# A change to a kernel

A Trainium2 kernel in raw Bass. Each change is traced through the code before it is run; then its result is given, and at the end why.

## The inputs

From the reference program:

~~~python
kernel_name = 'mk_gnn_resnorm_d4_gnn_r16_5b4d64'
~~~

The reference program's inputs, by name, type and shape:

~~~text
x: float32 [3125, 256]
src: int32 [100000]
dst: int32 [100000]
edge_attr_4: float32 [100000, 4]
edge_attr_8: float32 [100000, 8]
edge_weight: float32 [100000]
node_vec: float32 [3125]
L0_gnn_Wq: float32 [256, 256]
L0_gnn_bq: float32 [256]
L0_gnn_Wk: float32 [256, 256]
L0_gnn_bk: float32 [256]
L0_gnn_Wv: float32 [256, 256]
L0_gnn_bv: float32 [256]
L0_gnn_Wt: float32 [2, 8]
L0_gnn_bt: float32 [8]
L0_gnn_Wo: float32 [256, 256]
L0_gnn_bo: float32 [256]
L1_gnn_w1_s: float32 [64, 64]
L1_gnn_w1_v: float32 [64, 64]
L1_gnn_wsc_s: float32 [64, 64]
L1_gnn_wsc_v: float32 [64, 64]
L1_gnn_w2_s: float32 [128, 64]
L1_gnn_w2_v: float32 [128, 64]
L1_gnn_fc_w1: float32 [8, 64]
L1_gnn_fc_w2: float32 [64, 64]
L1_gnn_fc_w3: float32 [64, 256]
L1_gnn_g_s: float32 [64]
L1_gnn_g_v: float32 [64]
L2_gnn_Wq: float32 [256, 256]
L2_gnn_bq: float32 [256]
L2_gnn_Wk: float32 [256, 256]
L2_gnn_bk: float32 [256]
L2_gnn_Wv: float32 [256, 256]
L2_gnn_bv: float32 [256]
L2_gnn_Wo: float32 [256, 256]
L2_gnn_bo: float32 [256]
L3_gnn_W1: float32 [256, 256]
L3_gnn_b1: float32 [256]
L3_gnn_W2: float32 [256, 256]
L3_gnn_b2: float32 [256]
~~~

## The kernel

This version passes the check below. Parts that the changes do not touch are left out, as marked.

~~~python
from contextlib import ExitStack
import numpy as np
import concourse.bass as bass
from concourse import mybir
F32 = mybir.dt.float32
I32 = mybir.dt.int32
BF16 = mybir.dt.bfloat16
ALU = mybir.AluOpType
ACT = mybir.ActivationFunctionType
AX = mybir.AxisListType
P = 128
N_NODES = 3125
N_EDGES = 100000
D = 256
H = 8
# ... lines 16 to 19 left out
EC = 784
E_PAD = P * EC
NT = (N_NODES + P - 1) // P
LAST = N_NODES - (NT - 1) * P
NB = NT + 1
PAD_KEY = NB * P - 1
Q = 4
ME = Q * P
NM = (E_PAD + NB * (ME - 1)) // ME
U = 4
NM += -NM % U
NMA = NM + 6
# ... lines 32 to 35 left out
    def __init__(self, i, off, before=0, per=U):
        self.i, self.off, self.before, self.per = i, off, before, per
# ... lines 38 to 44 left out
class Chain:
    def __init__(self, engine, sem):
        self.e, self.sem, self.n, self.i, self.per, self.at = engine, sem, 0, 0, 0, 0
# ... lines 48 to 51 left out
    def wait(self, n=None):
        self.e.wait_ge(self.sem, self.i * self.per + (self.n if n is None else n))
    def enter(self, i, per):
        self.i, self.per, self.at = i, per, self.n
    def leave(self, times):
        assert self.n - self.at == self.per, (self.n - self.at, self.per)
        self.n = self.at + self.per * times
        self.i = self.per = 0
def top(ap):
    return ap.bitcast(BF16)[..., 1::2]
def bcast(ap, axis, shape):
    return ap.unsqueeze(axis).to_broadcast(shape)
def gnn_kernel(nc, io, out):
    ctx = ExitStack()
    with ctx:
        def sb(name, shape, dt=F32):
            return ctx.enter_context(nc.sbuf_tensor(name, shape, dt))
        def sem(name):
            return ctx.enter_context(nc.semaphore(name))
        def dram(name, shape, dt=F32):
            return nc.dram_tensor(name, shape, dt, kind="Internal").ap()
        WD, WS = 3, 16
        TT = NMA * Q
        recs = {"d": dram("rec_d", [P * TT, WD]), "s": dram("rec_s", [P * TT, WS])}
# ... lines 76 to 79 left out
        iota = sb("iota", [P, P])
        iota26 = sb("iota26", [P, NB])
        pcol = sb("pcol", [P, 1])
        ident = sb("ident", [P, P])
        ones = sb("ones", [P, P])
        x_sb = sb("x_sb", [P, NB, D])
        qz = sb("qz", [P, NB, D])
# ... lines 87 to 89 left out
        jmap = {"d": sb("jmap_d", [1, NMA], I32), "s": sb("jmap_s", [1, NMA], I32)}
        deg = sb("deg", [P, NB])
        rec = {"d": sb("rec_sb_d", [P, U, Q, WD + 1]), "s": sb("rec_sb_s", [P, U, Q, WS])}
        all_d = sb("all_d", [P, TT, WD])
        gat = sb("gat", [P, U, Q, 2 * D])
        oh = sb("oh", [P, U, Q, P])
        big = sb("big", [P, 4 * Q * D])
        work = sb("work", [P, 2432])
        tri = work[:, 0:P]
        small = sb("small", [P, 640])
        wts = sb("wts", [P, 3 * 2 * D])
        rows = sb("rows", [P, 3 * D])
        by_src = sb("by_src", [P, 3, EC + EC // (NM // U)])
        ps = ctx.enter_context(nc.psum_tensor("ps", [P, 8, 512], F32))
        sems = {}
        credits = []
        def S(name):
            if name not in sems:
                sems[name] = sem(name)
            return sems[name]
        T = nc.tensor
        V = nc.vector
        A = nc.scalar
        G = nc.gpsimd
        s_bar = sem("s_bar")
        the_vchain = Chain(None, S("c_vector"))
        def vchain(e):
            the_vchain.e = e
            return the_vchain
        bars = [0]
        programs = {k: [] for k in ("sync", "gpsimd", "scalar", "vector", "tensor")}
        def phase(**fns):
            bars[0] += 1
            meet = 5 * bars[0]
            for name, todo in programs.items():
                todo.append((fns.get(name), meet))
        ai = acc_raw[:, :, :].rearrange("p a b -> p (a b)")
        FREE = {"at": 0}
        def scratch(cols, dt=F32, shape=None):
            at = FREE["at"]
            FREE["at"] += cols
            assert FREE["at"] <= NB * (AC + D), FREE["at"]
            v = ai[:, at:at + cols]
            return v if dt == F32 else v.bitcast(dt)
# ... lines 134 to 195 stand in the diff
            G.iota(iota26[:, :], [[1, NB]], base=0, channel_multiplier=0,
                   allow_small_or_imprecise_dtypes=True).then_inc(S("s_iota"), 1)
            G.iota(pcol[:, :], [[1, 1]], base=0, channel_multiplier=1,
# ... lines 199 to 215 stand in the diff
                c(V.tensor_scalar(tmp_i, key_i, 7, None, ALU.arith_shift_right))
# ... lines 217 to 285 stand in the diff
            rr = ring[:, 0:2 * RH * WD].rearrange("p (h t w) -> p h t w", h=2, t=RH)
            pos_i = slots["d"]
            parts = ((0, idxs["d"]), (1, rels["d"]), (2, ew))
            def fill_ring(e):
                e.wait_ge(S("s_pos_d"), 1)
                def turn(i, at_i):
                    for h in range(2):
                        if at_i is not None:
                            e.wait_ge(slot_of[h], at_i * (16 * RH) + 16 * RH)
                        at = i * (2 * RH) + h * RH
                        for w, col in parts:
                            o = rr[:, h, :, w]
                            if w == 0:
                                o = o.bitcast(I32)
                            A.activation(o, col[:, bass.ds(at, RH)], ACT.Copy).then_inc(S("s_ring_d"), 1)
                        A.activation(pring[:, h * RH:(h + 1) * RH], pos_i[:, bass.ds(at, RH)], ACT.Copy)\
                            .then_inc(S("s_ring_d"), 1)
                turn(0, None)
                with e.Fori(0, EC // (2 * RH) - 1) as i:
# ... lines 305 to 310 stand in the diff
                        e.sem_inc(S("s_gp"), 1)
                        for t in range(RH):
                            e.indirect_dma_start(
                                out=recs["d"], out_offset=bass.IndirectOffsetOnAxis(
                                    ap=pring[:, h * RH + t:h * RH + t + 1], axis=0),
                                in_=rr[:, h, t, :], in_offset=None).then_inc(slot_of[h], 16)
                for h in range(2):
                    e.wait_ge(slot_of[h], 16 * RH * (EC // (2 * RH)))
            return fill_ring, scatter
        def write_by_src():
            group = EC // (NM // U) // 2
            assert group * 2 * (NM // U) == EC and 2 * group * WS <= 2 * D
            put = [S(f"s_put_s{g}") for g in range(2)]
            filled = [S(f"s_ring_s{g}") for g in range(2)]
            came = [S(f"s_attr_s{g}") for g in range(2)]
            rr = wts[:, 0:2 * group * WS].rearrange("p (g t w) -> p g t w", g=2, t=group)
            pr = rows[:, 128:128 + 2 * group].bitcast(I32)
            n = 16 * group
            def attrs(e, i, g, turn=None):
                if turn is not None:
                    e.wait_ge(put[g], turn * n + n)
                e.dma_start(rr[:, g, :, :], io["edge_attrs"][:, bass.ds(i, group), :]).then_inc(came[g], 16)
            def fill(e, i, g, turn=None):
                e.wait_ge(came[g], 16 if turn is None else turn * 16 + 32)
                for w in range(2):
                    A.activation(rr[:, g, :, w], by_src[:, w, bass.ds(i, group)], ACT.Copy)
                A.activation(pr[:, g * group:(g + 1) * group], by_src[:, 2, bass.ds(i, group)].bitcast(I32), ACT.Copy)\
                    .then_inc(filled[g], 1)
            def ahead(fn):
                def go(e, i, u):
                    if u >= 2:
                        g = u - 2
                        at = e.snap(i * (2 * group) + (2 + g) * group)
                        fn(e, at, g, i)
                return go
            def write(e, i, u):
# ... lines 347 to 349 left out
                e.sem_inc(S("s_gp"), 1)
# ... lines 351 to 358 left out
            def first(fn):
                return lambda e: [fn(e, g * group, g) for g in range(2)]
            return dict(sync=(first(attrs), ahead(attrs), lambda e: [e.wait_ge(came[g], 16 * (NM // U + 1)) for g in range(2)]),
                        scalar=(first(fill), ahead(fill), None),
                        gpsimd=(None, write, written))
        oh_wide = gat[0:1, :, :, :].rearrange("p a b c -> p (a b c)")
        def first_projection():
# ... lines 366 to 369 left out
            xt = work[:, 1024:2048].rearrange("p (u c) -> p u c", u=2)
            kv = big[:, 0:1024].rearrange("p (u c) -> p u c", u=2)
            table = kv0.rearrange("(j p) c -> j p c", p=P)
            def sync(e):
                for n, x in enumerate("qkv"):
                    e.dma_start(w[:, :, n * D:(n + 1) * D],
                                io[f"L0_gnn_W{x}"].rearrange("(c p) n -> p c n", p=P)).then_inc(s_w, 16)
                    e.dma_start(rows[:, n * D:(n + 1) * D],
                                io[f"L0_gnn_b{x}"].partition_broadcast(P)).then_inc(s_w, 16)
# ... lines 379 to 383 left out
            def tensor(e):
                e.wait_ge(s_go, 1)
                e.wait_ge(s_w, 16 * 6)
                def turn(j):
                    if j >= 2:
                        e.wait_ge(s_xt, j - 1)
                    for c in range(2):
                        last = T.transpose(ps[:, j % 2, c * P:(c + 1) * P], x_sb[:, j, c * P:(c + 1) * P], ident[:, :])
                    last.then_inc(s_turn, 1)
                turn(0)
                for j in range(NB):
                    if j + 1 < NB:
                        turn(j + 1)
                    e.wait_ge(s_xt, j + 1)
                    if j >= 2:
                        e.wait_ge(s_kv, j - 1)
                    for c in range(2):
                        T.matmul(ps[:, 2 + 2 * (j % 2), 0:D], xt[:, j % 2, c * P:(c + 1) * P], w[:, c, 0:D],
                                 start=(c == 0), stop=(c == 1))
                    for c in range(2):
                        last = T.matmul(ps[:, 3 + 2 * (j % 2), :], xt[:, j % 2, c * P:(c + 1) * P], w[:, c, D:3 * D],
                                        start=(c == 0), stop=(c == 1))
# ... lines 406 to 411 stand in the diff
                    e.wait_ge(s_turn, j + 1)
                    if j >= 2:
                        e.wait_ge(s_mm, j - 1)
                    V.tensor_copy(xt[:, j % 2, 0:D], ps[:, j % 2, 0:D]).then_inc(s_xt, 1)
                turned(0)
                for j in range(NB):
                    if j + 1 < NB:
                        turned(j + 1)
                    e.wait_ge(s_mm, j + 1)
                    if j >= 2:
                        e.wait_ge(s_out[j % 2], 16 * (j // 2))
                    V.tensor_tensor(qz[:, j, :], ps[:, 2 + 2 * (j % 2), 0:D], rows[:, 0:D], ALU.add).then_inc(s_qz, 1)
                    V.tensor_tensor(kv[:, j % 2, :], ps[:, 3 + 2 * (j % 2), :], rows[:, D:3 * D], ALU.add)\
# ... lines 425 to 432 stand in the diff
        def both(*fns):
            return lambda e: [fn(e) for fn in fns]
        phase(sync=both(load, project0["sync"]), vector=both(place, project0["vector"]),
              tensor=both(totals, project0["tensor"]), scalar=fill_ring, gpsimd=scatter)
        xs = work[:, 0:1024].rearrange("p (u c) -> p u c", u=2)
        xt = work[:, 1024:2048].rearrange("p (u c) -> p u c", u=2)
        stage = big[:, 0:1024].rearrange("p (u c) -> p u c", u=2)
        def stages(tag, *names, credit=CREDIT):
            made = {}
            for n in names:
                made[n] = sem(f"{tag}_{n}")
                credits.append((made[n], credit))
            return made
        def row_bcast(src):
            return src.partition_broadcast(P)
        tile_sems = stages("tile", "copy", "turn", "xt", "mm", "evac")
        s_w = sem("tile_w")
        s_out = [sem(f"tile_out{u}") for u in range(2)]
        credits += [(one, 1) for one in s_out]
        s_ready = sem("tile_ready")
        rounds = {"all": 0, "out": 0, "loads": 0}
        def project(tag, n_chunks, zin, loads, groups, evac, out_dma=None, prepare=None, prep_ws=None):
# ... lines 455 to 462 left out
            def load(e):
                for dst_ap, src_ap in loads:
                    e.dma_start(dst_ap, src_ap).then_inc(s_w, 16)
                if out_dma is not None:
                    with e.Fori(0, NB // 2) as i:
                        for u in range(2):
                            m = Macro(i, u, before, 2)
                            at = e.snap(m.index())
                            e.wait_ge(s["evac"], m.done())
                            out_dma(e, at, stage[:, u, :]).then_inc(s_out[u], 16)
                    for u in range(2):
                        e.wait_ge(s_out[u], 8 * (NB + kept) + 1)
            def copies(e):
                e.wait_ge(s_ready, ready)
                with e.Fori(0, NB // 2) as i:
                    for u in range(2):
                        m = Macro(i, u, before, 2)
                        e.wait_ge(s["turn"], m.done(2))
                        G.tensor_copy(xs[:, u, 0:wide], zin[:, bass.ds(m.index(), 1), 0:wide])\
                            .then_inc(s["copy"], 1)
            def tensor(e):
                e.wait_ge(s_w, loaded)
                e.wait_ge(s_ready, ready)
                with e.Fori(0, NB // 2) as i:
                    for u in range(2):
# ... lines 488 to 490 left out
                        for c in range(n_chunks):
                            last = T.transpose(ps[:, u, c * P:(c + 1) * P], xs[:, u, c * P:(c + 1) * P],
                                               ident[:, :])
                        last.then_inc(s["turn"], 1)
                        e.wait_ge(s["xt"], m.done())
                        e.wait_ge(s["evac"], m.done(2))
                        for b, c0, c1, terms in groups:
                            for n, (c, w) in enumerate(terms):
                                last = T.matmul(ps[:, 2 + 2 * u + b, c0:c1], xt[:, u, c * P:(c + 1) * P], w,
                                                start=(n == 0), stop=(n == len(terms) - 1))
                        last.then_inc(s["mm"], 1)
            def scalar(e):
                with e.Fori(0, NB // 2) as i:
                    for u in range(2):
# ... lines 505 to 507 left out
                        A.activation(xt[:, u, 0:wide], ps[:, u, 0:wide], ACT.Copy).then_inc(s["xt"], 1)
            def vector(e):
# ... lines 510 to 516 left out
                e.sem_inc(s_ready, 1)
                with e.Fori(0, NB // 2) as i:
                    for u in range(2):
# ... lines 520 to 523 left out
                        evac(e, m, ps[:, 2 + 2 * u:4 + 2 * u, :], stage[:, u, :]).then_inc(s["evac"], 1)
            phase(sync=load, gpsimd=copies, tensor=tensor, scalar=scalar, vector=vector)
        def store_rows(table, width):
            def go(e, m, src):
                t = table.rearrange("(j p) c -> j p c", p=P)
                return e.dma_start(t[bass.ds(m, 1)].rearrange("a p c -> p (a c)"), src[:, 0:width])
            return go
        junk = acc_raw[:, :, 0:D]
        def rstd(e, c, s_act, n, stat, scale, tmp):
            c(V.tensor_scalar(tmp, stat, scale, LN_EPS, ALU.mult, ALU.add))
            c.wait()
            e.sem_inc(s_act[0], 1)
# ... lines 536 to 538 left out
        def layernorm(tag, before=None, after=None, roots=()):
            s_act = (sem(f"{tag}_go"), sem(f"{tag}_root"))
            mean = small[:, 0:NB]
            var = small[:, 32:32 + NB]
            tmp = small[:, 64:64 + NB]
            todo = list(roots) + [tmp]
            def vector(e):
# ... lines 546 to 549 left out
                x = x_sb[:, :, :]
                c(V.tensor_reduce(mean, x, AX.X, ALU.add))
# ... lines 552 to 554 left out
                c(V.tensor_tensor(x, x, bcast(mean, 2, [P, NB, D]), ALU.subtract))
# ... lines 556 to 558 left out
                c(V.tensor_reduce(var, junk, AX.X, ALU.add))
                c.wait()
                rstd(e, c, s_act, n + 1, var, 1.0 / D, tmp)
                c(V.tensor_tensor(x, x, bcast(var, 2, [P, NB, D]), ALU.mult))
# ... lines 563 to 570 left out
        def macro_loops(ahead, first, body, after=None, start=0, side=None):
            def go(e):
                for m in range(ahead):
                    first(e, Macro(0, m))
# ... lines 575 to 578 left out
                with e.Fori(0, NM // U) as i:
# ... lines 580 to 588 left out
        iota4 = bcast(iota[:, :], 1, [P, Q, P])
        def attention(L, k, table):
            timed = L == 0
            only = ("ln", "mt", "dg", "mb", "td", "tx", "warm") if timed else ("s3", "st", "sp", "me")
            s = stages(f"a{L}", "rec", "oh", "tr", "oht", "qx", "prod", "mq", "f", "ef", "p", "pv", "sum", "flush", *only)
# ... lines 594 to 606 left out
            prod = big[:, 0:Q * D].rearrange("p (q c) -> p q c", q=Q)
            pvb = big[:, Q * D:Q * D + 2 * Q * AC].rearrange("p (u q c) -> p u q c", u=2, q=Q)
            col = lambda a, n: small[:, a:a + n]
# ... lines 610 to 635 left out
            def record(e, m):
                at = e.snap(m.index() * Q)
# ... lines 638 to 646 left out
            def sync_a(e, m):
                at = e.snap(m.index())
                e.wait_ge(s["prod"], m.done(U))
                e.dma_start(r_sb[:, m.u, :, :].rearrange("p q w -> p (q w)"),
                            r[bass.ds(at, 1)].rearrange("a p c -> p (a c)")).then_inc(s_rec[m.u], 16)
            def sync(e):
                if timed:
# ... lines 654 to 656 left out
                    for q in range(Q):
                        e.dma_start(bt4[:, q * H:(q + 1) * H], row_bcast(io["L0_gnn_bt"])).then_inc(S("s_wt"), 16)
                    e.dma_start(deg[:, :], io["node_vec"]).then_inc(S("s_wt"), 16)
# ... lines 660 to 665 left out
            def pool_a(e, m):
                have_record(e, m)
                e.wait_ge(s["pv"], m.done(U))
                e.sem_inc(S("s_gp"), 1)
# ... lines 670 to 684 left out
            def transposes(e, m):
                e.wait_ge(s["oh"], m.done())
                e.wait_ge(s["oht"], m.done(1))
                for q in range(Q):
                    last = T.transpose(turned[:, q * P:(q + 1) * P], top(oh[:, m.u, q, :]), identb)
                last.then_inc(s["tr"], 1)
            def queries(e, m, some=range(Q), j=None):
# ... lines 692 to 695 left out
                for q in some:
                    to = psQ[m.v][:, q * D:(q + 1) * D]
                    if timed:
                        last = T.matmul(to, oht[:, m.v, q * P:(q + 1) * P], qz[:, bass.ds(j, 1), :],
# ... lines 700 to 704 left out
                    last = T.matmul(to, o, top(qz[:, bass.ds(j, 1), :]), start=False, stop=True)
                if some[-1] == Q - 1:
                    last.then_inc(s["qx"], 1)
            def node_times(e, m):
# ... lines 709 to 712 left out
                for q in range(Q):
                    last = T.matmul(times[:, q, :], top(oht[:, m.v, q * P:(q + 1) * P]), tp[:, bass.ds(j, 1), :],
                                    start=True, stop=True)
                last.then_inc(s["tx"], 1)
            def maxima(e, m, z=None, ahead=None):
                if timed:
                    e.wait_ge(s["mq"], m.done())
                    T.transpose(bank7[0:H, 16:16 + P], mq, ident[:, :]).then_inc(s["mt"], 1)
# ... lines 721 to 723 left out
                    T.matmul(bank7[:, 144:144 + H], ones[0:H, :], dg, start=True, stop=True).then_inc(s["mb"], 1)
                else:
                    j = bucket(e, ahead)
                    e.wait_ge(s["s3"], m.done())
                    T.transpose(bank7[0:96, 192:256].bitcast(BF16), s3, identb).then_inc(s["st"], 1)
# ... lines 729 to 735 left out
                    for q in range(Q):
                        last = T.matmul(bank7[:, 152 + q * H:160 + q * H], oht[:, m.v, q * P:(q + 1) * P], mn,
                                        start=True, stop=True)
                    last.then_inc(s["me"], 1)
            def sums(e, m, some=range(Q)):
# ... lines 741 to 744 left out
                for q in some:
                    last = T.matmul(psO[m.v], oh[:, m.u, q, :], pvb[:, m.v, q, :], start=(q == 0), stop=(q == Q - 1))
                if some[-1] == Q - 1:
                    last.then_inc(s["sum"], 1)
            def node_scores(h, b, v):
# ... lines 750 to 753 left out
                T.matmul(ps[:, b, :], bigI, nh[v], start=False, stop=True).then_inc(s_hm, 1)
# ... lines 755 to 794 left out
            def preload(e, m):
                e.wait_ge(s["warm"], m.done(1))
                A.activation(warm, ones[:, 0:1], ACT.Exp).then_inc(s["warm"], 1)
# ... lines 798 to 834 left out
            def one_hot(e, m, q):
# ... lines 836 to 839 left out
                if q == Q - 1:
                    ins.then_inc(s["oh"], 1)
# ... lines 842 to 866 left out
            def score_timed(c, e, a, z, nxt, b, y):
# ... lines 868 to 885 left out
                V.tensor_reduce(mq, sc.rearrange("p (q h) -> p h q", q=Q), AX.X, ALU.max).then_inc(s["mq"], 1)
# ... lines 887 to 896 left out
                V.tensor_scalar(dg, ident[0:H, 0:H], mr, None, ALU.mult).then_inc(s["dg"], 1)
# ... lines 898 to 911 left out
            def score_plain(c, e, a, _z, nxt, _b, y):
# ... lines 913 to 928 left out
                V.tensor_tensor(s3[:, 64:96], r1, s3[:, 32:64], ALU.subtract).then_inc(s["s3"], 1)
# ... lines 930 to 967 left out
            def dve(e):
# ... lines 969 to 979 left out
                if timed:
                    e.sem_inc(S("c_nv"), 1)
# ... lines 982 to 996 left out
                e.sem_inc(s_go, 1)
# ... lines 998 to 1008 left out
                first = cc.n
# ... lines 1010 to 1048 left out
        def softmax_over_edges():
# ... lines 1050 to 1053 left out
            part = small[:, 8:16]
            rz = small[:, 16:24]
            def vector(e):
# ... lines 1057 to 1059 left out
                V.tensor_tensor(Fv, m_run[:, 0:NT, :], bcast(gmax, 1, [P, NT, H]), ALU.subtract).then_inc(S("n0_f"), 1)
# ... lines 1061 to 1063 left out
                V.tensor_reduce(part, den.rearrange("p j h -> p h j"), AX.X, ALU.add).then_inc(S("n0_f"), 1)
# ... lines 1065 to 1077 left out
            def tensor(e):
                e.wait_ge(S("n0_f"), 2)
                T.matmul(ps[:, 7, 0:H], ones[:, :], part, start=True, stop=True).then_inc(S("n0_z"), 1)
# ... lines 1081 to 1085 left out
        phase(vector=v_ln, scalar=a_ln)
        INV_SQRT3 = 3.0 ** -0.5
        y_scale = MUL ** -0.5
        def layer1():
# ... lines 1090 to 1124 left out
            at = work[0:Q * WS, 0:P]
# ... lines 1126 to 1138 left out
            def sync_a(e, m):
# ... lines 1140 to 1142 left out
                e.dma_start(r_sb[:, m.u, :, :].rearrange("p q w -> p (q w)"),
                            r[bass.ds(i, 1)].rearrange("a p c -> p (a c)")).then_inc(s_rec[m.u], 16)
            def sync(e):
                e.wait_ge(S("e1_go"), 1)
                for q in range(Q):
                    half, t = q // 2 * MUL, q % 2
                    e.dma_start(fc1[t][WS * q + 6:WS * q + 14, half:half + MUL], io["L1_gnn_fc_w1"]).then_inc(S("e1_fc"), 16)
                for half in (0, MUL):
                    e.dma_start(fc2[half:half + MUL, half:half + MUL], io["L1_gnn_fc_w2"]).then_inc(S("e1_fc"), 16)
                    e.dma_start(fc3[half:half + MUL, :], io["L1_gnn_fc_w3"]).then_inc(S("e1_fc"), 16)
                macro_loops(3, sync_a, lambda e, M: sync_a(e, M(3)))(e)
            def pool_a(e, m):
                e.wait_ge(s_rec[m.u], m.turns(16))
                e.wait_ge(s["msg"], m.done(U))
                e.sem_inc(S("s_gp"), 1)
# ... lines 1158 to 1162 left out
            def transposes(e, m):
                e.wait_ge(s_rec[m.u], m.turns(16))
                e.wait_ge(s["g2"], m.done(1))
                e.sem_inc(S("s_pe"), 1)
                T.transpose(ps[0:Q * WS, 0, 0:P], r_sb[:, m.u, :, :].rearrange("p q w -> p (q w)"), ident[:, :])                    .then_inc(s["tr"], 1)
            def layer_1(e, m):
                e.wait_ge(s["at"], m.done())
                e.wait_ge(s["g1"], m.done(1))
                for t in range(2):
                    last = T.matmul(ps[:, 1, t * P:(t + 1) * P], fc1[t], at, start=True, stop=True)
                last.then_inc(s["h1"], 1)
            def layer_2(e, m):
                e.wait_ge(s["g1"], m.done())
                e.wait_ge(s["g2"], m.done(1))
                e.sem_inc(S("s_pe"), 1)
                T.matmul(ps[:, 0, 0:2 * P], fc2, h1, start=True, stop=True).then_inc(s["h2"], 1)
            def layer_3(e, m):
                e.wait_ge(s["g2"], m.done())
                e.wait_ge(s["wr"], m.done(1))
                for t in range(2):
                    for half in (0, MUL):
                        q = half // MUL * 2 + t
                        last = T.matmul(psW[:, q].rearrange("p k n -> p (k n)"),
                                        h2[half:half + MUL, t * P:(t + 1) * P], fc3[half:half + MUL, :],
                                        start=True, stop=True)
                last.then_inc(s["w"], 1)
            def sums(e, m, q):
                if q == 0:
                    e.wait_ge(s["oh"], m.done())
# ... lines 1192 to 1215 left out
            def act(e, m):
                e.wait_ge(s["tr"], m.done())
                e.wait_ge(s["h1"], m.done(1))
                A.activation(at, ps[0:Q * WS, 0, 0:P], ACT.Copy).then_inc(s["at"], 1)
                e.wait_ge(s["h1"], m.done())
                e.wait_ge(s["h2"], m.done(1))
                A.activation(h1, ps[:, 1, 0:2 * P], ACT.Silu, scale=8.0 ** -0.5).then_inc(s["g1"], 1)
                e.wait_ge(s["h2"], m.done())
                e.wait_ge(s["w"], m.done(1))
                A.activation(h2, ps[:, 0, 0:2 * P], ACT.Silu, scale=MUL ** -0.5).then_inc(s["g2"], 1)
                e.wait_ge(s["w"], m.done())
                e.wait_ge(s["wr"], m.done(1))
                for q in range(Q):
                    last = A.activation(wac[:, q], psW[:, q, 0:3:2, :], ACT.Copy, scale=r_sb[:, m.u, q, 2:3])
                last.then_inc(s["wac"], 1)
            def one_hot(e, m, q):
# ... lines 1232 to 1235 left out
                if q == Q - 1:
                    ins.then_inc(s["oh"], 1)
# ... lines 1238 to 1264 left out
            def add_sums(c, e, m):
# ... lines 1266 to 1270 left out
                V.tensor_tensor(aj, aj, ps[:, 5 + m.v, :], ALU.add).then_inc(s["flush"], 1)
            def dve(e):
# ... lines 1273 to 1277 left out
                e.sem_inc(S("e1_go"), 1)
# ... lines 1279 to 1296 left out
            def scale(e):
# ... lines 1298 to 1300 left out
                e.sem_inc(s_act[0], 1)
# ... lines 1302 to 1369 left out
        def layer3():
# ... lines 1371 to 1374 left out
            def record(e, m):
                at = e.snap(m.index() * Q)
                e.wait_ge(s["sum"], m.done(U))
                A.activation(r_sb[:, m.u, :, 0:WD], all_d[:, bass.ds(at, Q), :], ACT.Copy).then_inc(s["rec"], 1)
            def sync(e):
                e.dma_start(x3.rearrange("(j p) c -> p j c", p=P), x_sb[:, :, :]).then_inc(S("e3_x"), 16)
                e.wait_ge(S("e3_x"), 16)
            def pool_a(e, m):
                e.wait_ge(s["rec"], m.done())
                e.wait_ge(s["sum"], m.done(U))
                e.sem_inc(S("s_gp"), 1)
# ... lines 1386 to 1393 left out
            def pe(e, m):
                e.wait_ge(s["oh"], m.done())
                e.wait_ge(s_gat[m.u], m.turns(64))
                e.wait_ge(s["flush"], m.done(2))
                for q in range(Q):
                    last = T.matmul(ps[:, 5 + m.v, 0:D], oh[:, m.u, q, :], gat[:, m.u, q, 0:D],
                                    start=(q == 0), stop=(q == Q - 1))
                last.then_inc(s["sum"], 1)
            def tensor(e):
                macro_loops(0, None, lambda e, M: pe(e, M(0)))(e)
            def dve_a(e, m):
                e.wait_ge(s["rec"], m.done())
                e.wait_ge(s["sum"], m.done(U))
                for q in range(Q):
                    last = V.tensor_scalar(oh[:, m.u, q, :], iota[:, :], r_sb[:, m.u, q, 1:2],
                                           r_sb[:, m.u, q, 2:3], ALU.is_equal, ALU.mult)
                last.then_inc(s["oh"], 1)
            def dve_b(e, m):
# ... lines 1412 to 1415 left out
                V.tensor_tensor(aj, aj, ps[:, 5 + m.v, 0:D], ALU.add).then_inc(s["flush"], 1)
# ... lines 1417 to 1439 left out
            def normalize(e, c, s_act):
# ... lines 1441 to 1448 left out
                e.sem_inc(s_act[0], 1)
# ... lines 1450 to 1461 left out
            def store(e):
                e.dma_start(out[0:(NT - 1) * P, :].rearrange("(j p) d -> p j d", p=P), x_sb[:, 0:NT - 1, :])\
                    .then_inc(S("s_out"), 16)
                e.dma_start(out[(NT - 1) * P:N_NODES, :], x_sb[0:LAST, NT - 1, :]).then_inc(S("s_out"), 16)
# ... lines 1466 to 1470 left out
        def run(e, todo):
            for fn, meet in todo:
                if fn:
                    fn(e)
                e.drain().then_inc(s_bar, 1)
                e.wait_ge(s_bar, meet)
        @block.sync
        def _(e):
            for counter, start in credits:
                e.sem_inc(counter, start)
            run(e, programs["sync"])
        @block.gpsimd
        def _(e):
            run(e, programs["gpsimd"])
        @block.scalar
        def _(e):
            run(e, programs["scalar"])
        @block.vector
        def _(e):
            run(e, programs["vector"])
        @block.tensor
        def _(e):
# ... lines 1493 to 1516 left out
def kernel(**inputs):
# ... lines 1518 to 1521 left out
    io = {name[3:]: nc.dram_tensor(name, a.shape, mybir.dt.from_np(a.dtype), kind="ExternalInput").ap()
# ... lines 1523 to 1526 left out
~~~

## The check

Each version is built for the chip and then run in the instruction-level simulator with its race detector on. The run must end, and the outputs must be finite and agree with the reference within bounds. A version can fail by a data race, a semaphore race, a deadlock, NaN or inf, wrong values, a read of memory that it has not written, or a refusal by the build. The simulator fills memory that was never written with NaN and refuses most reads of bytes that still belong to an earlier tile.

## Change 1, to the kernel above

~~~diff
--- before.py
+++ after.py
@@ -134,62 +134,71 @@
         key_i = scratch(EC, I32)
         tmp_i = scratch(EC, I32)
         bkt = scratch(EC)
+        pos = scratch(EC)
         rels = {"d": scratch(EC), "s": by_src[:, 1, 0:EC]}
         idxs = {"d": scratch(EC, I32), "s": by_src[:, 0, 0:EC].bitcast(I32)}
-        mask = qz[:, :, :].rearrange("p a b -> p (a b)")[:, 0:EC]
-        scan = qz[:, :, :].rearrange("p a b -> p (a b)")[:, EC:2 * EC]
-        pos = qz[:, :, :].rearrange("p a b -> p (a b)")[:, 2 * EC:3 * EC]
-        zero = qz[:, :, :].rearrange("p a b -> p (a b)")[:, 3 * EC:4 * EC]
         slots = {"d": scratch(EC, I32), "s": by_src[:, 2, 0:EC].bitcast(I32)}
         ew = scratch(EC)
-        cnt = small[:, 0:NB]
-        tot = small[:, 32:32 + NB]
-        tot_i = small[:, 64:64 + NB].bitcast(I32)
-        mac = small[:, 96:96 + NB]
-        inc = small[:, 128:128 + NB]
-        offs = small[:, 160:160 + NB]
-        zero26 = small[:, 192:192 + NB]
+        HE = EC // 2
+        many = qz[:, :, :].rearrange("p a b -> p (a b)")
+        in_bucket = [(many[:, b * HE:(b + 1) * HE] if b < 16 else big[:, (b - 16) * HE:(b - 15) * HE]).bitcast(BF16)
+                     for b in range(NB)]
+        room = gat[:, :, :, :].rearrange("p a b c -> p (a b c)")
+        FR = NMA
+        assert (NMA * ME // P) % FR == 0
+        FILLS = NMA * ME // P // FR
+        fills = {"d": room[:, 0:FR * WD], "s": room[:, FR * WD:FR * (WD + WS)]}
+        zero = room[0:NB, 6000:6000 + HE]
+        parts = room[0:96, 6400:6400 + HE].bitcast(BF16)
+        place_i = room[0:NB, 6800:6800 + EC].bitcast(I32)
+        part_i = room[0:NB, 7584:7584 + 600].bitcast(I32)
+        upto = work[0:NB, 128:128 + EC]
+        first = work[0:NB, 912:912 + EC]
+        tot = small[0:NB, 0:1]
+        tot_i = small[0:NB, 1:2].bitcast(I32)
+        mac = small[0:NB, 2:3]
+        offs = small[0:NB, 3:4]
+        inc = small[0:1, 32:32 + NB]
+        weigh = small[0:96, 320:333].bitcast(BF16)
+        strip = small[:, 336:362].bitcast(BF16)
+        tri_in = small[0:NB, 64:64 + NB]
         ring = small[:, 256:256 + 2 * 8 * WD]
         pring = small[:, 304:320].bitcast(I32)
         RH = 8
-        jcmp = big[0:1, :]
+        jcmp = oh[0:1, :, :, :].rearrange("p a b c -> p (a b c)")
         def consts_vector(e):
             c = vchain(e)
+            c(V.memset(x_sb[:, NT - 1:NB, :], 0.0))
             c(V.memset(zero, 0.0))
-            c(V.memset(x_sb[:, NT - 1:NB, :], 0.0))
-            c(V.memset(zero26, 0.0))
             c(V.memset(ones[:, :], 1.0))
+            c(V.memset(strip, 0.0))
+            c(V.memset(weigh, 0.0))
+            c.wait()
+            c(V.memset(strip[:, NB - 1:NB], 1.0))
             e.wait_ge(S("s_iota"), 4)
             c(V.tensor_scalar(ident[:, :], iota[:, :], pcol[:, 0:1], None, ALU.is_equal))
             c(V.tensor_scalar(tri, iota[:, :], pcol[:, 0:1], None, ALU.is_gt))
-            fill = gat[:, :, :, :].rearrange("p a b c -> p (a b c)")
-            c(V.memset(fill[:, 0:FR * WS], 0.0))
+            c(V.tensor_scalar(tri_in, iota[0:NB, 0:NB], pcol[0:NB, 0:1], None, ALU.is_ge))
             c.wait()
-            for w, part in ((WD, fill[:, 0:FR * WD]), (WS, fill[:, 0:FR * WS])):
-                v = part.rearrange("p (r w) -> p r w", w=w)
-                e.wait_ge(S("s_fill"), 0 if w == WD else 16 * (NMA * ME // P // FR))
-                c(V.memset(part, 0.0))
-                c.wait()
-                V.memset(v[:, :, 1:2], -1.0).then_inc(S("s_fillv"), 1)
-                e.wait_ge(S("s_fillv"), 1 if w == WD else 2)
-        FR = NMA
-        assert (NMA * ME // P) % FR == 0
+            for n in range(3):
+                c(V.tensor_scalar(weigh[32 * n:32 * n + NB, :], ident[32 * n:32 * n + NB, 32 * n:32 * n + NB],
+                                  float(256 ** n), None, ALU.mult))
+            c.wait()
         def consts_sync(e):
+            s_in = S("s_in_d")
+            e.dma_start(key_i, io["dst_key"]).then_inc(s_in, 16)
+            e.dma_start(idxs["d"], io["src_idx"]).then_inc(s_in, 16)
+            e.dma_start(ew, io["edge_weight"]).then_inc(s_in, 16)
             x_in = io["x"]
-            e.wait_ge(S("c_vector"), 2)
+            e.wait_ge(S("c_vector"), 1)
             e.dma_start(x_sb[:, 0:NT - 1, :],
                         x_in[0:(NT - 1) * P, :].rearrange("(j p) d -> p j d", p=P)).then_inc(S("s_x"), 16)
             e.dma_start(x_sb[0:LAST, NT - 1, :], x_in[(NT - 1) * P:N_NODES, :]).then_inc(S("s_x"), 16)
-            fill = gat[:, :, :, :].rearrange("p a b c -> p (a b c)")
-            n = 0
+            e.wait_ge(S("s_fillv"), 3)
             for w, k in ((WD, "d"), (WS, "s")):
-                e.wait_ge(S("s_fillv"), 1 if w == WD else 2)
                 r = recs[k].rearrange("(c p r) w -> c p (r w)", p=P, r=FR)
-                for b in range(NMA * ME // P // FR):
-                    e.dma_start(r[b], fill[:, 0:FR * w]).then_inc(S("s_fill"), 16)
-                    n += 16
-            e.wait_ge(S("s_fill"), n)
-            e.wait_ge(S("s_x"), 32)
+                for b in range(FILLS):
+                    e.dma_start(r[b], fills[k]).then_inc(S("s_fill"), 16)
         def consts_gpsimd(e):
             G.iota(iota[:, :], [[1, P]], base=0, channel_multiplier=0,
                    allow_small_or_imprecise_dtypes=True).then_inc(S("s_iota"), 1)
@@ -199,17 +208,25 @@
                    allow_small_or_imprecise_dtypes=True).then_inc(S("s_iota"), 1)
             G.iota(jcmp[:, 0:NMA], [[1, NMA]], base=0, channel_multiplier=0,
                    allow_small_or_imprecise_dtypes=True).then_inc(S("s_iota"), 1)
+            G.memset(room[:, 0:FR * (WD + WS)], 0.0).then_inc(S("s_fillv"), 1)
+            e.wait_ge(S("s_fillv"), 1)
+            for w, k in ((WD, "d"), (WS, "s")):
+                G.memset(fills[k].rearrange("p (r w) -> p r w", w=w)[:, :, 1:2], -1.0).then_inc(S("s_fillv"), 1)
         phase(sync=consts_sync, vector=consts_vector, gpsimd=consts_gpsimd)
         def sort(k):
             key_in, idx_in = (io["dst_key"], io["src_idx"]) if k == "d" else (io["src_key"], io["dst_idx"])
             rel, idx_i, pos_i = rels[k], idxs[k], slots[k]
             n_in = 3 if k == "d" else 2
             s_in = S(f"s_in_{k}")
+            s_mask, s_cnt, s_mac, s_pre, s_part, s_at, s_took = (S(f"s_sort_{n}") for n in (
+                "mask", "cnt", "mac", "pre", "part", "at", "took"))
+            one, each = (1, 0) if k == "d" else (2, NB)
+            halves_ = [slice(h * HE, (h + 1) * HE) for h in range(2)]
+            psC = ps[0:NB, 0:2, 0:HE]
+            psP = [ps[:, 4 + 2 * v:6 + 2 * v, 0:HE] for v in range(2)]
             def load(e):
                 e.dma_start(key_i, key_in).then_inc(s_in, 16)
                 e.dma_start(idx_i, idx_in).then_inc(s_in, 16)
-                if k == "d":
-                    e.dma_start(ew, io["edge_weight"]).then_inc(s_in, 16)
             def place(e):
                 c = vchain(e)
                 e.wait_ge(s_in, 16 * n_in)
@@ -217,69 +234,89 @@
                 c.wait()
                 c(V.tensor_copy(bkt, tmp_i))
                 c.wait()
+                for b in range(NB):
+                    V.tensor_scalar(in_bucket[b], bkt, iota26[:, b:b + 1], None, ALU.is_equal).then_inc(s_mask, 1)
                 c(V.tensor_scalar(tmp_i, key_i, P - 1, None, ALU.bitwise_and))
-                c.wait()
-                c(V.tensor_copy(rel, tmp_i))
                 c(V.memset(pos, 0.0))
                 if k == "s":
                     c(V.memset(by_src[:, :, EC:], 0.0))
-                with e.Fori(0, NB) as b:
-                    c.enter(b, 2)
+                e.wait_ge(s_cnt, one)
+                c(V.tensor_tensor_scan(upto[:, halves_[0]], psC[:, 0, :], zero, 0.0, ALU.add, ALU.add))
+                c.wait()
+                c(V.tensor_tensor_scan(upto[:, halves_[1]], psC[:, 1, :], zero, upto[:, HE - 1:HE], ALU.add, ALU.add))
+                c.wait()
+                c(V.tensor_scalar(tot_i, upto[:, EC - 1:EC], float(ME - 1), None, ALU.add))
+                c.wait()
+                c(V.tensor_scalar(tot_i, tot_i, ME.bit_length() - 1, None, ALU.arith_shift_right))
+                c.wait()
+                c(V.tensor_copy(mac, tot_i))
+                c.wait()
+                e.sem_inc(s_mac, 1)
+                for h in range(2):
+                    c(V.tensor_tensor(first[:, halves_[h]], upto[:, halves_[h]], psC[:, h, :], ALU.subtract))
+                e.wait_ge(s_pre, one)
+                c(V.tensor_scalar(offs, ps[0:NB, 2, 0:1], float(ME), None, ALU.mult))
+                c(V.tensor_copy(inc, ps[0:1, 2, 64:64 + NB]))
+                c.wait()
+                c(V.tensor_scalar(place_i, first, offs, None, ALU.add))
+                c.wait()
+                for h in range(2):
+                    c(V.tensor_scalar(part_i[:, 0:HE], place_i[:, halves_[h]], 255, None, ALU.bitwise_and))
                     c.wait()
-                    c(V.tensor_scalar(mask, bkt, iota26[:, bass.ds(b, 1)], None, ALU.is_equal))
+                    c(V.tensor_copy(parts[0:NB, halves_[h]], part_i[:, 0:HE]))
                     c.wait()
-                    c(V.tensor_reduce(cnt[:, bass.ds(b, 1)], mask, AX.X, ALU.add))
-                c.leave(NB)
-                c.wait()
-                e.drain().then_inc(S(f"s_cnt_{k}"), 1)
-                e.wait_ge(S(f"s_tot_{k}"), 1)
-                c(V.tensor_copy(tot, ps[:, 0, 0:NB]))
-                c(V.tensor_copy(offs, ps[:, 1, 0:NB]))
-                c.wait()
-                c(V.tensor_scalar(tot_i, tot, float(ME - 1), None, ALU.add))
-                c.wait()
-                c(V.tensor_scalar(tot_i, tot_i, ME.bit_length() - 1, None, ALU.arith_shift_right))
-                c.wait()
-                c(V.tensor_copy(mac, tot_i))
-                c.wait()
-                c(V.tensor_tensor_scan(inc, mac, zero26, 0.0, ALU.add, ALU.add))
-                c.wait()
-                c(V.tensor_tensor(mac, inc, mac, ALU.subtract))
-                c.wait()
-                c(V.scalar_tensor_tensor(offs, mac, float(ME), offs, ALU.mult, ALU.add))
-                c.wait()
-                c(V.tensor_scalar(offs, offs, 1.0, None, ALU.subtract))
+                    c(V.tensor_scalar(part_i[:, 0:HE], place_i[:, halves_[h]], 8, 255, ALU.arith_shift_right,
+                                      ALU.bitwise_and))
+                    c.wait()
+                    c(V.tensor_copy(parts[32:32 + NB, halves_[h]], part_i[:, 0:HE]))
+                    c.wait()
+                    c(V.tensor_scalar(part_i[:, 0:HE], place_i[:, halves_[h]], 16, None, ALU.arith_shift_right))
+                    c.wait()
+                    c(V.tensor_copy(parts[64:64 + NB, halves_[h]], part_i[:, 0:HE]))
+                    c.wait()
+                e.sem_inc(s_part, 1)
+                c(V.tensor_copy(rel, tmp_i))
+                for b in range(NB):
+                    e.wait_ge(s_at, each + b + 1)
+                    V.copy_predicated(pos.rearrange("p (h n) -> p h n", h=2),
+                                      in_bucket[b].bitcast(mybir.dt.int16).rearrange("p (h n) -> p h n", h=2),
+                                      psP[b % 2]).then_inc(s_took, 1)
+                e.wait_ge(s_took, each + NB)
+                c(V.tensor_copy(pos_i, pos))
+                c.wait()
+                c(V.tensor_scalar(tmp_i, pos_i, P.bit_length() - 1, None, ALU.arith_shift_right))
+                c(V.tensor_scalar(key_i, pos_i, P - 1, None, ALU.bitwise_and))
+                c.wait()
+                V.scalar_tensor_tensor(pos_i, key_i, float(TT), tmp_i, ALU.mult, ALU.add)\
+                    .then_inc(S(f"s_pos_{k}"), 1)
                 jf = jcmp[:, NMA:2 * NMA]
                 wide = oh_wide[:, 0:NMA * NB].rearrange("p (m b) -> p m b", b=NB)
+                e.wait_ge(S("s_fill"), 16 * 2 * FILLS)
                 c(V.tensor_tensor(wide, bcast(jcmp[:, 0:NMA], 2, [1, NMA, NB]),
-                                  bcast(inc[0:1, :], 1, [1, NMA, NB]), ALU.is_ge))
+                                  bcast(inc, 1, [1, NMA, NB]), ALU.is_ge))
                 c.wait()
                 c(V.tensor_reduce(jf, wide, AX.X, ALU.add))
                 c.wait()
                 c(V.tensor_scalar(jmap[k][:, :], jf, float(NB - 1), None, ALU.min))
-                with e.Fori(0, NB) as b:
-                    c.enter(b, 4)
-                    c.wait()
-                    c(V.tensor_scalar(mask, bkt, iota26[:, bass.ds(b, 1)], None, ALU.is_equal))
-                    c.wait()
-                    c(V.tensor_tensor_scan(scan, mask, zero, offs[:, bass.ds(b, 1)], ALU.add, ALU.add))
-                    c.wait()
-                    c(V.tensor_tensor(scan, scan, mask, ALU.mult))
-                    c.wait()
-                    c(V.tensor_tensor(pos, pos, scan, ALU.add))
-                c.leave(NB)
-                c.wait()
-                c(V.tensor_copy(pos_i, pos))
-                c.wait()
-                c(V.tensor_scalar(tmp_i, pos_i, P.bit_length() - 1, None, ALU.arith_shift_right))
-                c(V.tensor_scalar(key_i, pos_i, P - 1, None, ALU.bitwise_and))
-                c.wait()
-                V.scalar_tensor_tensor(pos_i, key_i, float(TT), tmp_i, ALU.mult, ALU.add)\
-                    .then_inc(S(f"s_pos_{k}"), 1)
             def totals(e):
-                e.wait_ge(S(f"s_cnt_{k}"), 1)
-                T.matmul(ps[:, 0, 0:NB], ones[:, :], cnt, start=True, stop=True)
-                T.matmul(ps[:, 1, 0:NB], tri, cnt, start=True, stop=True).then_inc(S(f"s_tot_{k}"), 1)
+                for b in range(NB):
+                    e.wait_ge(s_mask, each + b + 1)
+                    for h in range(2):
+                        last = T.matmul(psC[:, h, :], strip[:, NB - 1 - b:2 * NB - 1 - b], in_bucket[b][:, halves_[h]],
+                                        start=(b == 0), stop=(b == NB - 1))
+                last.then_inc(s_cnt, 1)
+                e.wait_ge(s_mac, one)
+                T.matmul(ps[0:NB, 2, 0:1], tri[0:NB, 0:NB], mac, start=True, stop=True)
+                T.matmul(ps[0:1, 2, 64:64 + NB], mac, tri_in, start=True, stop=True).then_inc(s_pre, 1)
+                e.wait_ge(s_part, one)
+                for b in range(NB):
+                    if b >= 2:
+                        e.wait_ge(s_took, each + b - 1)
+                    for h in range(2):
+                        T.matmul(psP[b % 2][:, h, :], top(tri), in_bucket[b][:, halves_[h]], start=True, stop=False)
+                        last = T.matmul(psP[b % 2][:, h, :], weigh[:, b:b + 1].to_broadcast([96, P]),
+                                        parts[:, halves_[h]], start=False, stop=True)
+                    last.then_inc(s_at, 1)
             return load, place, totals
         def write_by_dst():
             slot_of = [S(f"s_put_d{h}") for h in range(2)]
@@ -305,6 +342,7 @@
                     turn(i + 1, i)
             def scatter(e):
                 per = len(parts) + 1
+                e.wait_ge(S("s_fill"), 16 * 2 * FILLS)
                 with e.Fori(0, EC // (2 * RH)) as i:
                     for h in range(2):
                         e.wait_ge(S("s_ring_d"), i * (2 * per) + (h + 1) * per)
@@ -406,6 +444,7 @@
                     last.then_inc(s_mm, 1)
             def vector(e):
                 e.wait_ge(s_w, 16 * 6)
+                e.wait_ge(S("s_x"), 32)
                 e.wait_ge(S("s_pos_s"), 1)
                 e.sem_inc(s_go, 1)
                 def turned(j):
@@ -425,8 +464,8 @@
                         .then_inc(s_kv, 1)
                 e.wait_ge(s_qz, NB)
             return dict(sync=sync, tensor=tensor, vector=vector)
-        load, place, totals = sort("d")
-        phase(sync=load, vector=place, tensor=totals)
+        _, place, totals = sort("d")
+        phase(vector=place, tensor=totals)
         fill_ring, scatter = write_by_dst()
         load, place, totals = sort("s")
         project0 = first_projection()
~~~

### Trace

1. Hunks in order.
   - Hunk 1 (scratch and constants): `pos` moves to scratch. The one-hots `in_bucket` go to `qz` and `big` as BF16. `zero`, `parts`, `place_i` and `part_i` are placed in `gat` through `room`. `upto` and `first` go in `work`; `weigh`, `strip` and `tri_in` in `small`; `jcmp` in `oh`. The fill memsets leave Vector, and the loads for "d" move into `consts_sync`.
   - Hunk 2: GpSimd memsets `room` and the -1 columns. `sort` gains seven semaphores, with `psC` on banks 0-1 and `psP` on banks 4-7.
   - Hunk 3: counting and ranking move to TensorE, with `copy_predicated` on Vector.
   - Hunks 4-6: `scatter` waits on `s_fill`, the projection waits on `s_x`, and the "d" phase has no sync function.

2. Sizes. NT = 25, NB = 26, ME = 512. NM = 113638 // 512 = 221, rounded up to 224, so NMA = FR = 230 and FILLS = 230*512/128/230 = 4. HE = 392. `many` takes 16*392 = 6272 of the 6656 columns of `qz`. `big` takes 10*392 = 3920 of 4096. Scratch holds eight blocks of 784, or 6272 columns, under `NB * (AC + D)`, which is at least 6656. `room` has 4*4*512 = 8192 columns, and the furthest use is 7584+600 = 8184. `work` is used to 1696 of 2432. All fit.

3. Do the `small` pieces collide? `pring` is 304:320, `weigh` 320:333 (26 BF16), `strip` 336:362 (52 BF16), `tri_in` 64:90, `inc` 32:58, `ring` 256:304. They are disjoint. `strip[:, NB - 1 - b:2 * NB - 1 - b]` is 25:51 for b=0, with the one at local column 0. For b=25 it is 0:26, with the one at local column 25. Each bucket's count therefore lands on PSUM partition b.

4. First phase ordering. Sync waits for `c_vector` 1, and the first chained instruction is now the `x_sb` memset, so the x loads follow that write. `s_fillv` reaches 3 after the zero memset and both -1 memsets, and the -1 memsets wait for value 1. The fill DMAs wait for 3. `s_fill` totals 2*4*16 = 128, which is what `16 * 2 * FILLS` expects. `wide` covers columns 0:5980 of `gat` row 0 and is written after that wait, so it neither races with a fill nor reaches `zero` at 6000.

5. Moved waits. The `s_x` wait now sits in the projection's `vector`, ahead of `e.sem_inc(s_go, 1)`, and TensorE waits for `s_go` before transposing `x_sb`. `s_in_d` reaches 48 and `place` waits for 16*3. For "s", `load` still brings two inputs, against `n_in` = 2. `scatter` writes `rec_d` only after `s_fill` 128.

6. Counting. Vector makes mask b with an `s_mask` increment. TensorE waits for `each + b + 1`: 1, 14 and 26 for b=0, 13 and 25 in "d". In "s" the base is 26. The two groups accumulate in separate banks, with `start` only at b=0. `s_cnt` is 1 and later 2, matching `one`. Each scan reads one PSUM tensor and one SBUF tensor, and the second takes its seed from `upto[:, HE-1:HE]` after `c.wait()`.

7. Macro prefix. `tri[0:NB, 0:NB]` with `mac` gives the exclusive sum in bank 2, column 0. `mac` with `tri_in` gives the inclusive row at column 64. Does the second `start=True` spoil the first result? The Trainium skill (PSUM) says it clears bits and not data, and neither result is accumulated later. Meanwhile Vector reads banks 0 and 1, not 2, and reads bank 2 after `s_pre`.

8. Ranking handshake. For b=0 and 1, TensorE writes banks 4-5 and 6-7 at once. For b=2 it waits `s_took >= each + 1`, for b=25 `each + 24`. Vector waits `each + b + 1` on `s_at`. The pairs alternate without a bank clash, and no cycle arises. Place values stay below 117760, and three 8-bit parts weighted 1, 256 and 65536 represent that exactly.

9. Who writes every row the ranking matmul reads? The call is `T.matmul(psP[b % 2][:, h, :], weigh[:, b:b + 1].to_broadcast([96, P]), parts[:, halves_[h]], start=False, stop=True)`. It contracts over partitions 0-95. `weigh` is fully defined by `V.memset(weigh, 0.0)` followed by three 26-row diagonals. `parts` is `room[0:96, 6400:6400 + HE]`. Its writers are `parts[0:NB, ...]`, `parts[32:32 + NB, ...]` and `parts[64:64 + NB, ...]`: rows 0-25, 32-57 and 64-89. Rows 26-31, 58-63 and 90-95 have no writer among them.

10. Could another instruction cover those 18 rows? `G.memset(room[:, 0:FR * (WD + WS)], 0.0)` covers columns 0:230*19 = 0:4370, well below 6400. `V.memset(zero, 0.0)` covers rows 0-25 at 6000:6392. `place_i` and `part_i` begin at 6800 and 7584 and span rows 0-25. `wide` is row 0 only. No earlier phase exists in the printed code that writes `gat`. The old fill memset reached only 230*16 = 3680, and it is removed. So the rows still hold the NaN fill.

11. Does the zero weight protect the result? Each output of the matmul is the sum over 96 rows of weight times part. For row 26 that is 0 times NaN, which is NaN, and the sum becomes NaN for all 128 output partitions and every column. It happens at b=0, h=0 of sort "d", and at every later b. `copy_predicated` puts NaN into `pos` wherever the mask is set, then `tensor_copy(pos_i, pos)` makes scatter offsets from it. This does not depend on schedule.

12. Remaining places. `kv` and `xt` of the projection reuse `big` and `work`, but after `s_pos_s`, behind all `s_at` and `s_took` waits. `jcmp` in `oh` is not touched by the printed projection. The copies from partition 0 to 32 and 64 have one tensor input, so the Vector two-input quadrant hazard does not arise. Nothing here fails earlier.

13. Weighing. Synchronisation, bounds and arithmetic close. The certain fault is the 18 unwritten rows of `parts` in a 96-row contraction, reached in the second phase. The root is a read of never-written bytes, and it shows itself as NaN in the ranking matmul, since the fill value is NaN. The forecast is a NaN failure, with an unwritten-read report as the nearest alternative label.

Verdict before the run: it produces NaN or inf (chance of passing: 5 in 100).

### Result

The version read memory that it had not written, or went out of bounds.

~~~text
RuntimeError: Attempt to read data for sbuf tensor gat (id: 21) accessed memory that's partially uninitialized
~~~

## Trying a fix

Steps 9 to 11 found it. The message's tensor `gat` holds `parts`, rows 0-95; "partially uninitialized" fits the 18 rows that no copy writes while the 96-row matmul reads them. A repair must define those rows before the first ranking matmul; one memset beside that of `weigh` serves both sorts.

~~~diff
--- before.py
+++ after.py
@@ -174,4 +174,5 @@
             c(V.memset(strip, 0.0))
             c(V.memset(weigh, 0.0))
+            c(V.memset(parts, 0.0))
             c.wait()
             c(V.memset(strip[:, NB - 1:NB], 1.0))
~~~

All 96 rows of `parts` are written in the first phase, whose barrier precedes the copies; no printed write touches the gap rows afterwards, so both sorts read zeros there. The chained count grows by one after the `x_sb` memset, so the wait for `c_vector` 1 keeps its meaning. No space is added. The remaining risk is a fault hidden until now, such as consecutive `copy_predicated` writes to `pos` without a wait between them. Chance of passing: 82 in 100.

The patched version failed with a data race.

~~~text
RaceCondition: Single-core race (core 0)
WRITE(acc) without proper synchronization with prior op WRITE(acc) which is DVE instruction #67, but this WRITE is only synchronized with DVE instructions through #65.
Prior Instruction I-2298 : DVE CopyPredicated wait:S[s_sort_at]>=1 out=[dt.float32@acc_set+2352:[[13520, 128], [1, 784]]] in=[dt.int16@qz_set:[[13312, 128], [1, 784]], dt.float32@ps_set+2048:[[4096, 128], [512, 2], [1, 392]]]  update:S[s_sort_took]++1
Current Instruction I-2300 : DVE CopyPredicated wait:S[s_sort_at]>=2 out=[dt.float32@acc_set+2352:[[13520, 128], [1, 784]]] in=[dt.int16@qz_set+784:[[13312, 128], [1, 784]], dt.float32@ps_set+3072:[[4096, 128], [512, 2], [1, 392]]]  update:S[s_sort_took]++1
~~~

### A second try, on top of the first

The run shows the first fault is gone and another that it hid now appears: masks, counts and the first ranking matmuls pass. The new message names two `CopyPredicated` instructions on one output, the 784 columns at `acc_set+2352`, which is `pos`. I-2298 (`s_sort_at` >= 1) is b=0 of sort "d"; I-2300 (>= 2) is b=1. The prior write is DVE #67; the current one is synchronized only through #65. The change's loop waits on `s_at` alone. TensorE gates `s_at` by `each + b - 1` on `s_took`, so adjacent copies stay unordered. Every copy therefore needs its predecessor's completion. `s_took` already carries it: waiting for `each + b` asks 0 and 1 in "d", 26 and 27 in "s". The same loop serves both sorts.

~~~diff
--- before.py
+++ after.py
@@ -279,4 +279,5 @@
                 c(V.tensor_copy(rel, tmp_i))
                 for b in range(NB):
+                    e.wait_ge(s_took, each + b)
                     e.wait_ge(s_at, each + b + 1)
                     V.copy_predicated(pos.rearrange("p (h n) -> p h n", h=2),
~~~

Each copy now waits for all earlier copies into `pos`, so adjacent writes are ordered and the increments of `s_took` come one after another. No deadlock follows: the count that copy b awaits comes from copies 0 to b-1 alone, and TensorE asks for one fewer still. The counts themselves are unchanged. The remaining risk is a fault beyond this loop, in the slot arithmetic or the second sort beside the projection, that the run has not yet reached. Chance of passing: 77 in 100.

The patched version passed the check.

The runs confirm both edits: the first message went with the memset, the race with the wait, and the patched version passed; it was not run on a chip. The patch cures both faults. The first try says that a repair must define the gap rows, which is too strong: a repair could also leave them out of the contraction. The added wait orders adjacent `copy_predicated` calls, while TensorE may still rank the next bucket in the other bank pair. At b=0 the added wait asks for a count already reached, so it orders nothing new there.

## Why change 1 failed

The first rule is the check's own: no read of memory that was never written. A zero in `weigh` does not exempt a row, because the operand is still read. Before the change the sort's matmuls, over all 128 partitions, took `ones`, `tri` and `cnt`, each written in full.

The second rule is the race detector's: two Vector writes to the same bytes need a wait or an explicit drain that orders them, although one engine issues both. The two accumulating matmuls into one half of `psP` have no wait between them, and the check passed them. No element is set in the masks of two buckets, so the runs do not show that the unordered copies would change a value. Before the change `c.wait()` preceded each add into `pos` in the bucket loop.

On a chip the unwritten rows would hold leftovers. A finite leftover times zero adds nothing, but a NaN or infinity would spoil every position in its column. No chip run shows it (not run).

The trace in hindsight. The cause was found, but the reported form was missed. Steps 9 and 10 decided it, and they hold.

Step 13 is false in "it shows itself as NaN in the ranking matmul" and in "The forecast is a NaN failure": the simulator refused the read of `gat` before any NaN came out, the form that the step ranked second. The flow of NaN in step 11 was therefore never reached in this run.

Step 13 is also false in "Synchronisation, bounds and arithmetic close". Step 8 tested the bank handshake, but never asked whether consecutive `copy_predicated` writes into `pos` need a wait between them. The run of the first try reported that race.

Step 12's projection remarks partly rest on left-out lines.

To carry over. When an operand is put together from several writes, as with the blocks at 32-row offsets here, count what the instruction reads against what was written. Zero weights do not make the gap rows unread. When successive Vector instructions write the same bytes, look for a wait that orders them as well.
